# A change to a kernel

A Trainium2 kernel in raw Bass. Each change is traced through the code before it is run; then its result is given, and at the end why.

## The inputs

From the reference program:

~~~python
kernel_name = 'mk_early_fusion_embed_d1_tok_img768_r4_867a82'
~~~

The reference program's inputs, by name, type and shape:

~~~text
x: float32 [32, 3, 96, 96]
x_txt: int32 [32, 128]
L0_tok_stem_w: float32 [96, 3, 4, 4]
L0_tok_stem_b: float32 [96]
L0_tok_bn1_g: float32 [96]
L0_tok_bn1_b: float32 [96]
L0_tok_bn1_m: float32 [96]
L0_tok_bn1_v: float32 [96]
L0_tok_off_w: float32 [32, 96, 4, 4]
L0_tok_off_b: float32 [32]
L0_tok_dcn_w: float32 [192, 96, 4, 4]
L0_tok_dcn_b: float32 [192]
L0_tok_bn2_g: float32 [192]
L0_tok_bn2_b: float32 [192]
L0_tok_bn2_m: float32 [192]
L0_tok_bn2_v: float32 [192]
L0_txt_weight: float32 [50257, 192]
L0_attn_Wq: float32 [192, 192]
L0_attn_bq: float32 [192]
L0_attn_Wk: float32 [192, 192]
L0_attn_bk: float32 [192]
L0_attn_Wv: float32 [192, 192]
L0_attn_bv: float32 [192]
L0_attn_Wo: float32 [192, 192]
L0_attn_bo: float32 [192]
L0_ffn_w1: float32 [512, 192, 16]
L0_ffn_w2: float32 [192, 512, 16]
~~~

## The kernel

This version passes the check below. Parts that the changes do not touch are left out, as marked.

~~~python
from contextlib import ExitStack
import concourse.bass as bass
from concourse import mybir
ALU = mybir.AluOpType
ACT = mybir.ActivationFunctionType
F32 = mybir.dt.float32
F32R = mybir.dt.float32r
BF16 = mybir.dt.bfloat16
I32 = mybir.dt.int32
AX_X = mybir.AxisListType.X
P = 128
B = 32
D = 192
D0, D1 = 128, 64
C1 = 96
K = 4
TAPS = K * K
HS = 24
PIX = HS * HS
HO = 6
VIS = HO * HO
TXT = 128
TOK = VIS + TXT
ROWS = TOK // 2
PAIRS = B // 2
PT = 2 * TOK
ALL = B * TOK
SAMPLES = TAPS * VIS
PATCH = 3 * TAPS
ROWC = 5
PIXC = ROWC * HS
NPIXC = -(-HS // ROWC)
PADPIX = NPIXC * PIXC
LASTPIX = PIX - (NPIXC - 1) * PIXC
HEADS, DH = 12, 16
HG = HEADS // 4
KPAD = 96
HID = 512
# ... lines 39 to 43 left out
NEG = -1.0e30
SPL_SCALE = 13.0 / 32.0
# ... lines 46 to 48 left out
class Step:
    def __init__(self, engine, sem, base=0):
        self.engine, self.sem, self.base, self.n = engine, sem, base, 0
# ... lines 52 to 55 left out
    def after(self, n):
        self.engine.wait_ge(self.sem, self.base + n)
    def run(self, ins):
        self.after(self.mark(ins))
def memories(nc, stack):
    def sb(name, shape, dt=F32):
        return stack.enter_context(nc.sbuf_tensor(name, shape, dt))
    def ps(name, shape):
        return stack.enter_context(nc.psum_tensor(name, shape, F32))
    def sem(name):
        return stack.enter_context(nc.semaphore(name))
    return sb, ps, sem
def share(nc, stack, *groups):
    found = []
    for g, group in enumerate(groups):
        with ExitStack() as own:
# ... lines 72 to 77 stand in the diff
    s.run(nc.vector.tensor_scalar(std, var, EPS, None, ALU.add))
    dve.wait_ge(pow_done, 1)
    s.run(nc.vector.tensor_tensor(half, inv, inv, ALU.mult))
    s.run(nc.vector.tensor_tensor(half, half, std, ALU.mult))
    s.run(nc.vector.tensor_scalar(half, half, -0.5, 1.5, ALU.mult, ALU.add))
    s.run(nc.vector.tensor_tensor(inv, inv, half, ALU.mult))
    s.run(nc.vector.tensor_tensor(inv, inv, gamma, ALU.mult))
# ... lines 85 to 91 stand in the diff
        w = sb("stem_weights", [P, C1])
        w_rows = sb("stem_weights_by_channel", [P, KPAD + 1])
        vec = sb("norm_vectors", [P, 3, 5])
        half = sb("norm_half", [P, 3])
        std = sb("norm_std", [P, 3])
        ident = sb("stem_identity", [P, P])
        turned = ps("stem_turned", [P, 512])
        chan = ps("by_channel", [P, 2, 2, 512])
        pix = ps("by_pixel", [P, 2, 512])
# ... lines 101 to 107 left out
        vectors_in = sem("vectors_in")
        zeroed = sem("stem_zeroed")
        patch_zeroed, ones_set = sem("stem_patch_zeroed"), sem("stem_ones")
# ... lines 111 to 123 left out
        block = stack.enter_context(nc.Block())
        @block.sync
        def _(sp):
            sp.dma_start(vec[0:C1], vec_in).then_inc(vectors_in, 16)
            sp.wait_ge(zeroed, 2)
            sp.dma_start(w_rows[0:C1, 0:PATCH], stem_w).then_inc(vectors_in, 16)
            sp.dma_start(ident[:], ident_in).then_inc(vectors_in, 16)
            sp.wait_ge(ones_set, 2)
            for u in range(2):
                sp.dma_start(patch[u][0:PATCH, 0:PIX], patches[:, u, :]).then_inc(patch_in[u], 16)
            def results_out(t, u):
                sp.wait_ge(stem_read, 2 * (4 * t + u) + 2)
                sp.dma_start(pix_scr[bass.ds(4 * t + u, 1), :, :].rearrange("b p n -> p (b n)"),
                             by_pixel[u][0:PIXC, :]).then_inc(pixel_out[u], 16)
                sp.wait_ge(q_done, 4 * t + u + 1)
                sp.dma_start(txt_scr[bass.ds((4 * t + u) * TXT, TXT), :], quant[u][:, :]).then_inc(txt_out[u], 16)
            with sp.Fori(0, B // 4 - 1) as t:
                for u in range(4):
                    sp.wait_ge(stem_done, 4 * t + u + 1)
                    sp.dma_start(patch[u % 2][0:PATCH, 0:PIX],
# ... lines 144 to 149 stand in the diff
                    sp.wait_ge(stem_done, 4 * t + u + 1)
                    sp.dma_start(patch[u][0:PATCH, 0:PIX], patches[:, 4 * t + u + 2, :]).then_inc(patch_in[u], 16)
                results_out(t, u)
            for u in range(4):
                sp.wait_ge(txt_out[u], 16 * (B // 4))
                sp.wait_ge(pixel_out[u], 16 * (B // 4))
        @block.gpsimd
        def _(pool):
            pool.dma_start(idx[:, :], txt_idx).then_inc(idx_in, 16)
            pool.memset(half[:, :], -0.5).then_inc(zeroed, 1)
            pool.memset(w_rows[:, :], 0.0).then_inc(zeroed, 1)
            pool.wait_ge(zeroed, 2)
            pool.wait_ge(bn, 1)
            pool.tensor_tensor(inv[0:C1, :], std[0:C1, :], half[0:C1, :], ALU.pow).then_inc(bn_pow, 1)
            pool.wait_ge(idx_in, 16)
            for b in range(B):
                if b >= 4:
                    pool.wait_ge(q_done, b - 3)
                pool.indirect_dma_start(emb[b % 4][:, :], None, table,
                                        bass.IndirectOffsetOnAxis(idx[:, b:b + 1], 0)).then_inc(emb_in[b % 4], 16)
        @block.vector
        def _(dve):
# ... lines 172 to 175 left out
            for u in range(2):
                nc.vector.memset(patch[u][KPAD:KPAD + 1, :], 1.0).then_inc(ones_set, 1)
            dve.wait_ge(vectors_in, 48)
            fold_norms(nc, dve, s, bn_pow, vec, std, inv, half, shift)
            nc.vector.tensor_scalar(w_rows[0:C1, 0:PATCH], w_rows[0:C1, 0:PATCH], inv[0:C1, 0:1], None,
                                    ALU.mult).then_inc(w_scaled, 1)
            nc.vector.tensor_copy(w_rows[0:C1, KPAD:KPAD + 1], shift[0:C1, 0:1]).then_inc(w_scaled, 1)
            dve.wait_ge(w_turned, 1)
            nc.vector.tensor_copy(w[0:KPAD + 1, :], turned[0:KPAD + 1, 0:C1]).then_inc(w_ready, 1)
            def image(t, u, first):
                dve.wait_ge(scaled, 8 * t + 2 * u + 1)
                y = hT_all[0:C1, bass.ds((4 * t + u) * PIX, PIX)].rearrange("p (h n) -> p h n", h=2)
                nc.vector.tensor_tensor(y, chan[0:C1, u % 2, :, 0:PIX // 2], y, ALU.max).then_inc(stem_read, 1)
                dve.wait_ge(scaled, 8 * t + 2 * u + 2)
                y = by_pixel[u][0:PIXC, :]
                nc.vector.tensor_tensor(y, pix[0:PIXC, u % 2, 0:NPIXC * C1], y, ALU.max).then_inc(stem_read, 1)
# ... lines 192 to 204 left out
                nc.vector.tensor_tensor(q[:, :], e[:, :], q[:, :], ALU.add).then_inc(q_done, 1)
# ... lines 206 to 211 left out
        def _(pe):
            pe.wait_ge(w_scaled, 2)
            nc.tensor.transpose(turned[0:KPAD + 1, 0:C1], w_rows[0:C1, :], ident[0:C1, 0:C1]).then_inc(w_turned, 1)
            pe.wait_ge(w_ready, 1)
            pe.wait_ge(ones_set, 2)
            def image(t, u, first):
                pe.wait_ge(patch_in[u], 16 * t + 16)
                if not first:
                    pe.wait_ge(stem_read, 4 * t + 2 * u - 2)
                x = patch[u]
# ... lines 222 to 230 stand in the diff
                image(0, u, True)
            with pe.Fori(1, B // 2) as t:
                for u in range(2):
                    image(t, u, False)
        @block.scalar
        def _(act):
            def image(t, u, first):
                act.wait_ge(stem_done, 4 * t + u + 1)
                if not first:
                    act.wait_ge(pixel_out[u], 16 * t)
                y = hT_all[0:C1, bass.ds((4 * t + u) * PIX, PIX)].rearrange("p (h n) -> p h n", h=2)
                nc.scalar.activation(y, chan[0:C1, u % 2, :, 0:PIX // 2], ACT.Copy, scale=SLOPE).then_inc(scaled, 1)
                nc.scalar.activation(by_pixel[u][0:PIXC, :], pix[0:PIXC, u % 2, 0:NPIXC * C1], ACT.Copy,
                                     scale=SLOPE).then_inc(scaled, 1)
            for u in range(4):
                image(0, u, True)
# ... lines 247 to 281 stand in the diff
                    last = nc.tensor.matmul(acc[g * C2:(g + 1) * C2, 0:GI * VIS], w[0:C1, kk, :],
# ... lines 283 to 306 stand in the diff
        clipped = sem("sample_clipped")
        weights = sem("sample_weights")
        product = sem("sample_product")
        stored = sem("sample_stored")
# ... lines 311 to 317 stand in the diff
            for u in range(2):
                load(u, u)
            with sp.Fori(1, B // 2) as t:
                for u in range(2):
                    sp.wait_ge(dist, 2 * t + u - 1)
                    load(2 * t + u, u)
        @block.gpsimd
        def _(pool):
            def load(b, u):
                pool.dma_start(h[u][0:PIXC, :], pix_scr[bass.ds(b, 1), :, :].rearrange("b p n -> p (b n)")
                               ).then_inc(h_in[u], 16)
            for u in range(2):
                load(u, u)
            with pool.Fori(1, B // 2) as t:
                for u in range(2):
                    pool.wait_ge(product, 2 * t + u - 1)
                    load(2 * t + u, u)
        @block.vector
        def _(dve):
            def weigh(t, u, first):
                s = Step(dve, clipped, 2 * (2 * t + u))
                dve.wait_ge(dist, 2 * t + u + 1)
                s.mark(nc.vector.tensor_scalar(hx[u][0:PIXC, :], hx[u][0:PIXC, :], 1.0, 1.0, ALU.min, ALU.subtract))
                s.run(nc.vector.tensor_scalar(dy[u][0:PIXC], dy[u][0:PIXC], 1.0, 1.0, ALU.min, ALU.subtract))
                if not first:
                    dve.wait_ge(product, 2 * t + u - 1)
                nc.vector.tensor_tensor(wt[0:PIXC, u], dy[u][0:PIXC],
                                        hx[u][0:PIXC, :].rearrange("p (a n) -> p a n", a=1)
                                        .to_broadcast([PIXC, NPIXC, SAMPLES]), ALU.mult).then_inc(weights, 1)
            for u in range(2):
                weigh(0, u, True)
            with dve.Fori(1, B // 2) as t:
                for u in range(2):
# ... lines 351 to 365 stand in the diff
                act.wait_ge(product, 2 * t + u + 1)
                nc.scalar.activation(
                    samp_all[0:C1, :, bass.ds((2 * t + u) * VIS, VIS)],
                    acc[0:C1, u, :, 0:S2].rearrange("p h (k n) -> p h k n", n=VIS), ACT.Copy).then_inc(stored, 1)
            distances(0, 0, True)
            distances(0, 1, True)
            with act.Fori(1, B // 2) as t:
                for u in range(2):
                    distances(t, u, False)
                    store(t - 1, u)
            for u in range(2):
                store(B // 2 - 1, u)
        @block.tensor
        def _(pe):
            def image(t, u, first):
                pe.wait_ge(h_in[u], 16 * t + 16)
                pe.wait_ge(weights, 2 * t + u + 1)
# ... lines 383 to 413 stand in the diff
        tok_out = sem("deform_out")
# ... lines 415 to 438 stand in the diff
                for kk in range(TAPS):
                    last = nc.tensor.matmul(acc[:, t % 4, 0:D], samp_all[0:C1, kk, t * P:(t + 1) * P],
                                            w[0:C1, kk, :], start=(kk == 0), stop=(kk == TAPS - 1))
# ... lines 442 to 455 stand in the diff
                y = tok[:, t, :]
                s.run(nc.vector.tensor_tensor(y, acc[:, t % 4, 0:D], rows[:, 0, :], ALU.mult))
                s.run(nc.vector.tensor_tensor(y, y, rows[:, 1, :], ALU.add))
                s.run(nc.vector.scalar_tensor_tensor(y, y, SLOPE, y, ALU.mult, ALU.max))
                dve.sem_inc(tok_ready, 1)
def layer_stats(nc, dve, s, held, x, stats, mv, ve):
# ... lines 462 to 465 left out
    for n in range(4):
        last = s.mark(nc.vector.bn_aggr(mv[0:ROWS, n, :], stats[0:ROWS, n, :]))
    s.after(last)
    s.mark(nc.vector.tensor_scalar(ve[0:ROWS, :], mv[0:ROWS, :, 1], EPS, None, ALU.add))
def layer_rest(nc, dve, s, pow_done, pow_count, x, xn, mv, ve, rstd, tmp):
# ... lines 471 to 475 left out
    s.run(nc.vector.tensor_tensor(rstd[0:ROWS, :], rstd[0:ROWS, :], tmp[0:ROWS, :], ALU.mult))
    for n in range(4):
        last = nc.vector.tensor_scalar(xn[0:ROWS, n, 0:D], x[0:ROWS, n, :], mv[0:ROWS, n, 0:1],
                                       rstd[0:ROWS, n:n + 1], ALU.subtract, ALU.mult)
        if n < 3:
            s.mark(last)
# ... lines 482 to 488 stand in the diff
    WINDOW = ([(p, slice(65 + 32 * p, TOK)) for p in range(PIECES)] + [(2, slice(0, 17))],
              [(p, slice(0, min(49 + 32 * p, TOK - 65))) for p in range(PIECES)] + [(0, slice(TOK - 17, TOK))])
# ... lines 491 to 510 stand in the diff
        resid = [sb(f"attend_resid{u}", [P, 4, D]) for u in range(2)]
# ... lines 512 to 519 stand in the diff
        mx = sb("attend_max", [P, 2, 4, 32])
        mh = sb("attend_max_high", [P, TOK], F32R)
        mT = sb("attend_max_split", [P, TOK], F32R)
        prT = sb("attend_probs", [P, 2, HEADS, TOK])
        total = sb("attend_total", [P, SC])
        rec = sb("attend_rec", [P, SC])
        oT = sb("attend_oT", [P, HG, TOK])
        h2 = [sb(f"attend_h{u}", [P, 4, D]) for u in range(2)]
        sc = ps("scores_by_query", [P, 2, 512])
# ... lines 529 to 537 stand in the diff
        filled = [sem(f"spare_filled{i}") for i in range(2)]
# ... lines 539 to 542 left out
        inverted = sem("attend_inverted")
# ... lines 544 to 553 stand in the diff
        SPLIT0, SPLITS = 2 * HG + 1, 2 * HG + 2
# ... lines 555 to 562 left out
        def start(k):
# ... lines 564 to 571 stand in the diff
            def load(t, u):
                b = bass.ds(2 * t, 2)
                even, odd = x[u][:, 0:4:2, :], x[u][:, 1:4:2, :]
                sp.dma_start(even[0:VIS], vis[:, b, :]).then_inc(x_in[u], 16)
                sp.dma_start(even[VIS:ROWS], txt[0:rest, b, :]).then_inc(x_in[u], 16)
                sp.dma_start(odd[0:ROWS], txt[rest:TXT, b, :]).then_inc(x_in[u], 16)
# ... lines 578 to 583 left out
            sp.dma_start(w_raw[:], a["w1"].rearrange("p i (h r) o -> p (i h) (r o)", h=2)).then_inc(w1_in, 16)
# ... lines 585 to 595 left out
        def _(pool):
            pool.memset(minus_half[:, :], -0.5).then_inc(half_set, 1)
            pool.memset(mx[:], 0.0).then_inc(zeros_set, 1)
            pool.memset(ones[:], 1.0).then_inc(ones_set, 1)
            for u in range(2):
                pool.memset(va[u][:], 0.0).then_inc(zeros_set, 1)
# ... lines 602 to 610 stand in the diff
                pool.tensor_tensor(rstd[0:ROWS, :], ve[0:ROWS, :], minus_half[0:ROWS, :], ALU.pow).then_inc(pow_done, 1)
                if not (isinstance(tt, int) and tt == 0):
                    pool.wait_ge(h_ready, 2 * t - 2)
                pool.tensor_tensor(resid[u][0:ROWS], x[u][0:ROWS],
                                   bo[0:ROWS, :, :].to_broadcast([ROWS, 4, D]), ALU.add).then_inc(resid_ready, 1)
            pair(0, 0)
            pair(0, 1)
            with pool.Fori(1, PAIRS // 2) as tt:
                for u in range(2):
# ... lines 620 to 637 stand in the diff
                layer_stats(nc, dve, Step(dve, ln, LN_STEPS * (2 * tt + u)), dve_held, x[u], stats, mv, ve)
# ... lines 639 to 654 left out
            def low(at, count, dst, high, factor):
# ... lines 656 to 658 left out
                nc.vector.scalar_tensor_tensor(dst, high.bitcast(F32), factor, xb[:, bank, 0:cols], ALU.mult,
                                               ALU.add).then_inc(emptied[bank], 1)
            def low_x(t, i, at):
                bank, c = at
                dve.wait_ge(x_high, 3 * t + (1, 3)[i])
                dst, high = ((xl, xh), (xr, xr))[i]
                rows, to = ((slice(0, D0), slice(0, D0)), (slice(0, D1), slice(D1, P)))[i]
                nc.vector.tensor_tensor(dst[to, :], xb[rows, bank, 0:PT], high[rows, :].bitcast(F32),
                                        ALU.subtract).then_inc(emptied[bank], 1)
# ... lines 668 to 763 left out
            pair(PAIRS // 2 - 1, 1, more=False, more2=False)
# ... lines 765 to 774 stand in the diff
                act.wait_ge(filled[bank], c + 1)
                for dst in ((xh,), (xr, xe))[i]:
                    nc.scalar.activation(dst[0:rows, :], xb[0:rows, bank, 0:PT], ACT.Copy).then_inc(x_high, 1)
            def high(dst, at):
                bank, c = at
                act.wait_ge(filled[bank], c + 1)
                nc.scalar.activation(dst, xb[:, bank, 0:dst.shape[-1]], ACT.Copy).then_inc(split, 1)
            def sums(at):
                bank, c = at
                act.wait_ge(filled[bank], c + 1)
                nc.scalar.activation(total[:], xb[:, bank, 0:SC], ACT.Copy).then_inc(emptied[bank], 1)
# ... lines 786 to 821 left out
            pair(PAIRS // 2 - 1, 0)
# ... lines 823 to 831 stand in the diff
                    pe.wait_ge(emptied[bank], c)
# ... lines 833 to 836 left out
            def turn_x(t, i, at):
                d, rows = ((0, D0), (D0, D1))[i]
# ... lines 839 to 842 left out
                for n in range(4):
                    last = nc.tensor.transpose(xb[0:rows, bank, n * ROWS:(n + 1) * ROWS],
                                               xn[0:ROWS, n, d:d + rows], ident[0:ROWS, 0:ROWS])
                last.then_inc(filled[bank], 1)
# ... lines 847 to 855 left out
            def values(i, at):
                bank = claim(at)
                for n in range(2):
# ... lines 859 to 864 left out
                    last = nc.tensor.matmul(y, xe[0:D1 + 2, cols], wvl[0:D1 + 2, 1, :], start=False, stop=True)
# ... lines 866 to 879 left out
            def add_mask(scores, n, tiles, stop):
                for p, cols in WINDOW[n]:
                    for row, bank in tiles:
                        r = slice(32 * row, 32 * row + 32)
                        last = nc.tensor.matmul(
# ... lines 885 to 917 left out
            def mix(u, i, at, sums):
                bank = claim(at)
                for g in range(HG):
                    for c in range(2):
                        for j in range(4):
                            left = ones[0:ROWS, :] if sums else va[u][0:ROWS, 2 * i + c, 4 * g + j, :]
                            last = nc.tensor.matmul(xb[32 * j:32 * j + 32, bank, g * TOK:(g + 1) * TOK], left,
                                                    prT[0:ROWS, c, HG * j + g, :], start=(c == 0), stop=(c == 1))
                last.then_inc(filled[bank], 1)
            def project_out(at, mixed):
                bank = claim(at)
                read(mixed)
                for n in range(2):
                    for g in range(HG):
                        last = nc.tensor.matmul(xb[0:ROWS, bank, n * D:(n + 1) * D], oT[:, g, n * ROWS:(n + 1) * ROWS],
                                                wo[:, g, :], start=(g == 0), stop=(g == HG - 1))
                last.then_inc(filled[bank], 1)
            def pair(tt, u, first=False, more=True):
                t = 2 * tt + u
                v = 1 - u
                for i in range(2):
# ... lines 939 to 970 left out
                    if more:
                        if i == 0:
                            for g in range(HG):
                                project(wkh, wkl, g, use(t, K_[g]))
# ... lines 975 to 978 left out
                    mix(u, i, use(t, MIX[i]), False)
# ... lines 980 to 992 stand in the diff
            for q in range(4):
# ... lines 994 to 1003 left out
def spline_phase(nc, a, h_scr, hid_scr, out, w_raw, w1_in):
    S1 = 6
    W2X = 2 * D0
    MC = HID // P
    HALVES = 8
    RING = 4
    HALF = S1 // 2
    HC = HALF * PT
# ... lines 1012 to 1016 left out
    with ExitStack() as stack:
        sb, ps, sem = memories(nc, stack)
# ... lines 1019 to 1023 left out
        (w_low,), spare = share(nc, stack, layer1_low, layer2_spare)
        f_low, v_high, v_low, s_ = spare[0:4], spare[4:6], spare[6:8], spare[8]
        w2_split = spare[9]
        (w2,), (w_high,) = share(nc, stack, [("spline2_weights", [P, 4, 4 * CH, D], F32)],
                                 [("spline1_weights_high", [P, HALVES, HALF * HID], F32R)])
# ... lines 1029 to 1036 left out
        ident = sb("spline1_identity", [P, P])
# ... lines 1038 to 1043 left out
        acc = ps("spline1_acc", [P, MC, 512])
# ... lines 1045 to 1052 left out
        const_in, half_set, fold_set = sem("spline_const_in"), sem("spline1_half_set"), sem("spline_fold_set")
# ... lines 1054 to 1070 left out
        block = stack.enter_context(nc.Block())
# ... lines 1072 to 1138 left out
        def _(pool):
            pool.memset(minus_half[:, :], -0.5).then_inc(half_set, 1)
            for n, v in enumerate((-6.0, -4.0, -2.0)):
                pool.memset(fold[:, n:n + 1], v).then_inc(fold_set, 1)
            pool.wait_ge(half_set, 1)
            def power(t):
                pool.wait_ge(ln, LN_STEPS * t + LN_VAR)
                pool.tensor_tensor(rstd[0:ROWS, :], ve[0:ROWS, :], minus_half[0:ROWS, :], ALU.pow).then_inc(pow_done, 1)
            def double(t):
                pool.wait_ge(xn_ready, t + 1)
                pool.sem_inc(pool_held, 1)
                pool.tensor_copy(xn[0:ROWS, :, D:W2X], xn[0:ROWS, :, D0:D]).then_inc(twice, 1)
            power(0)
            double(0)
            with pool.Fori(1, PAIRS) as t:
                power(t)
                double(t)
# ... lines 1156 to 1414 left out
        def _(pe):
# ... lines 1416 to 1425 left out
            def layer1(k, first=False, more=True):
                for j in range(HALVES):
# ... lines 1428 to 1430 left out
                    for m in range(MC):
                        if j == 0 and not first:
                            pe.wait_ge(emptied, MC * (k - 1) + m + 1)
                        for r in range(HALF):
                            start, stop = j == 0 and r == 0, j == HALVES - 1 and r == HALF - 1
                            at = r * HID + m * P
                            high, low = w_high[:, j, at:at + P], w_low[:, j, at:at + P]
                            x_high, x_low = (f[j % RING][:, part * HC + r * PT:part * HC + (r + 1) * PT]
# ... lines 1439 to 1442 left out
                            last = nc.tensor.matmul(z, low, x_high, start=False, stop=stop)
# ... lines 1444 to 1448 left out
            def layer2(q, u, first=False):
                z = acc2[:, u, 0:D]
                for i in range(4):
# ... lines 1452 to 1457 left out
                    for r in range(4 * CH):
                        cols = slice(r * P, (r + 1) * P)
                        start, stop = i == 0 and r == 0, i == 3 and r == 4 * CH - 1
                        if r < CH:
                            nc.tensor.matmul(acc2[:, u, 0:2 * D], f_high[i][:, cols],
                                             w2_split[:, i, r].rearrange("p s o -> p (s o)"), start=start, stop=False)
                            last = nc.tensor.matmul(z, f_low[i][:, cols], w2_split[:, i, r, 0, :],
                                                    start=False, stop=False)
                        else:
                            cols = slice((r - CH) * P, (r - CH + 1) * P)
                            last = nc.tensor.matmul(z, f_rest[i][:, cols], w2[:, i, r, :],
                                                    start=False, stop=stop)
                    last.then_inc(f_used, 1)
            pe.wait_ge(const_in, 48)
# ... lines 1472 to 1484 left out
def program(nc, a, out):
    def scratch(name, *shape):
        return nc.dram_tensor(name, shape, F32, kind="Internal").ap()
    txt_scr = scratch("txt_scr", B * TXT, D)
    pos_scr = scratch("pos_scr", B, 2 * SAMPLES)
# ... lines 1490 to 1516 stand in the diff
    def rep(*v):
        v = np.stack([np.asarray(x) for x in v])
        return np.broadcast_to(v[None], (P,) + v.shape)
    x = np.asarray(i["x"])
    tap = np.arange(TAPS)
    at = np.arange(HO) * K
    grid = np.zeros((TAPS, 2, HO, HO), f32)
# ... lines 1524 to 1538 left out
    at = np.arange(32)[:, None, None, None] + ROWS * np.arange(2)[:, None, None] + 32 * np.arange(3)[:, None]
    dist = np.abs(at - np.arange(TOK)) * (at - ROWS * np.arange(2)[:, None, None] < ROWS)
    to = np.arange(32)[:, None, None] + 32 * np.arange(3)[:, None]
    wo = np.zeros((4, 32, HG, D), f32)
# ... lines 1543 to 1555 left out
    return {
# ... lines 1557 to 1565 left out
        "pick": np.tile(-((row % 32 == group) | (row % 32 == HG + group)).astype(f32)[..., None], (1, 1, ROWS)),
# ... lines 1567 to 1569 left out
        "mask": np.tile(np.where(dist <= 64, 0.0, NEG).astype(f32), (4, 1, 1, 1)),
        "piece": np.tile((to == np.arange(ROWS)).astype(f32), (4, 1, 1)),
# ... lines 1572 to 1577 left out
        "off_bias": np.tile(np.asarray(i["L0_tok_off_b"])[:, None], (4, 1)),
        "off_grid": np.tile(grid.reshape(2 * TAPS, VIS), (4, 8)),
# ... lines 1580 to 1593 left out
~~~

## The check

Each version is built for the chip and then run in the instruction-level simulator with its race detector on. The run must end, and the outputs must be finite and agree with the reference within bounds. A version can fail by a data race, a semaphore race, a deadlock, NaN or inf, wrong values, a read of memory that it has not written, or a refusal by the build. The simulator fills memory that was never written with NaN and refuses most reads of bytes that still belong to an earlier tile.

## Change 1, to the kernel above

~~~diff
--- before.py
+++ after.py
@@ -72,6 +72,44 @@
             keep = stack if g == len(groups) - 1 else own
             found.append([keep.enter_context(nc.sbuf_tensor(name, shape, dt)) for name, shape, dt in group])
     return found
+class Constants:
+    PIECES = 3
+    def __init__(self, nc, stack, a):
+        sb, ps, sem = memories(nc, stack)
+        self.pix_neg = sb("pixel_neg", [P, NPIXC + 1])
+        self.ident = sb("identity_all", [P, P])
+        self.rows = sb("deform_rows", [P, 2, D])
+        sizes = (("wq", HG * P), ("wk", HG * P), ("wv", D))
+        self.high = [sb(f"attend_{k}_high", [P, 2, n], F32R) for k, n in sizes]
+        self.low = [sb(f"attend_{k}_low", [P, 2, n], F32R) for k, n in sizes]
+        self.wo = sb("attend_wo", [P, HG, D])
+        self.pieceb = sb("window_piece_bf16", [P, self.PIECES, ROWS], BF16)
+        self.maskb = sb("window_mask_bf16", [P, 2, self.PIECES, TOK], BF16)
+        self.pickr = sb("attend_pick_r", [P, HG, ROWS], F32R)
+        self.minus_low = sb("attend_minus_low", [P, 2])
+        self.xe = sb("attend_x_rest_ones", [P, PT], F32R)
+        self.bo = sb("attend_bo", [P, 1, D])
+        self.offset_in, self.pixel_in, self.attend_in = sem("offset_in"), sem("pixel_in"), sem("attend_const_in")
+    def stage(self, nc, stack, a):
+        sb = memories(nc, stack)[0]
+        sizes = (("wq", HG * P), ("wk", HG * P), ("wv", D))
+        self.off_w = sb("offset_weights", [P, TAPS, 2 * TAPS])
+        self.off_bias = sb("offset_bias", [P, 1])
+        self.off_grid = sb("offset_grid", [P, 8 * VIS])
+        self.raw = [sb(f"attend_{k}", [P, 3, n]) for k, n in sizes]
+        self.rest_low = sb("attend_rest_low", [P, 1])
+        self.piece = sb("window_piece", [P, self.PIECES, ROWS])
+        self.mask = sb("window_mask", [P, 2, self.PIECES, TOK])
+        self.pick = sb("attend_pick", [P, HG, ROWS])
+        self.ones_row = sb("attend_ones_row", [P, PT])
+        self.loads = ((self.off_w[0:C1], a["off_w"], self.offset_in), (self.off_bias[:], a["off_bias"], self.offset_in),
+                      (self.off_grid[:], a["off_grid"], self.offset_in), (self.ident[:], a["identity"], self.offset_in),
+                      (self.pix_neg[0:PIXC], a["pix_neg"], self.pixel_in),
+                      *((dst[:], a[k], self.attend_in) for dst, k in
+                        ((self.raw[0], "wq"), (self.raw[1], "wk"), (self.raw[2], "wv"), (self.wo, "wo"),
+                         (self.rest_low, "rest_low"), (self.mask, "mask"), (self.piece, "piece"), (self.pick, "pick"),
+                         (self.minus_low, "minus_low"), (self.bo, "bo"))))
+        self.attend_count = 16 * (len(self.loads) - 5)
 def fold_norms(nc, dve, s, pow_done, vec, std, inv, half, shift):
     bias, gamma, beta, mean, var = (vec[0:C1, :, j] for j in range(5))
     std, inv, half, shift = (y[0:C1, :] for y in (std, inv, half, shift))
@@ -85,7 +123,7 @@
     s.run(nc.vector.tensor_tensor(shift, bias, mean, ALU.subtract))
     s.run(nc.vector.tensor_tensor(shift, shift, inv, ALU.mult))
     s.run(nc.vector.tensor_tensor(shift, shift, beta, ALU.add))
-def stem_phase(nc, patches, stem_w, vec_in, ident_in, inv, shift, hT_all, pix_scr, txt_idx, table, txt_scr):
+def stem_phase(nc, c, patches, stem_w, vec_in, ident_in, inv, shift, hT_all, pix_scr, txt_idx, table, txt_scr):
     with ExitStack() as stack:
         sb, ps, sem = memories(nc, stack)
         patch = [sb(f"patch{u}", [P, PADPIX]) for u in range(2)]
@@ -144,6 +182,8 @@
                                  patches[:, bass.ds(4 * t + u + 2, 1), :].rearrange("p b n -> p (b n)")
                                  ).then_inc(patch_in[u % 2], 16)
                     results_out(t, u)
+            for dst, src, done in c.loads:
+                sp.dma_start(dst, src).then_inc(done, 16)
             for u in range(4):
                 t = B // 4 - 1
                 if u < 2:
@@ -222,9 +262,9 @@
                 for h in range(2):
                     nc.tensor.matmul(chan[0:C1, u, h, 0:PIX // 2], w[0:KPAD + 1, :],
                                      x[0:KPAD + 1, h * PIX // 2:(h + 1) * PIX // 2], start=True, stop=True)
-                for c in range(NPIXC):
-                    last = nc.tensor.matmul(pix[0:PIXC, u, c * C1:(c + 1) * C1],
-                                            x[0:KPAD + 1, c * PIXC:(c + 1) * PIXC], w[0:KPAD + 1, :],
+                for part in range(NPIXC):
+                    last = nc.tensor.matmul(pix[0:PIXC, u, part * C1:(part + 1) * C1],
+                                            x[0:KPAD + 1, part * PIXC:(part + 1) * PIXC], w[0:KPAD + 1, :],
                                             start=True, stop=True)
                 last.then_inc(stem_done, 1)
             for u in range(2):
@@ -247,35 +287,46 @@
             with act.Fori(1, B // 4) as t:
                 for u in range(4):
                     image(t, u, False)
-def offset_phase(nc, off_w, off_vec, grid, hT_all, pos_scr):
+def offset_phase(nc, c, inv, shift, hT_all, pos_scr):
     GI = 8
     NG = B // GI
     C2 = 2 * TAPS
     with ExitStack() as stack:
         sb, ps, sem = memories(nc, stack)
-        w = sb("offset_weights", [P, TAPS, C2])
-        bias = sb("offset_bias", [P, 1])
-        base = sb("offset_grid", [P, GI * VIS])
+        w, bias, base = c.off_w, c.off_bias, c.off_grid
+        ones = sb("deform_ones", [P, P])
+        diag = sb("deform_diagonal", [P, 4, C1])
+        spread = ps("deform_spread", [P, 512])
         pos = sb("offset_pos", [P, GI * VIS])
         acc = ps("offset_acc", [P, 512])
-        weights_in = sem("offset_weights_in")
+        ones_set = sem("deform_ones_set")
+        w_high, attend_ready = sem("attend_w_high"), sem("attend_consts")
+        diag_ready, spread_ready, rows_ready = sem("deform_diagonal"), sem("deform_spread"), sem("deform_rows")
         conv_done = sem("offset_conv_done")
         pos_ready = sem("offset_pos_ready")
         pos_out = sem("offset_pos_out")
         block = stack.enter_context(nc.Block())
         @block.sync
         def _(sp):
-            sp.dma_start(w[0:C1, :, :], off_w).then_inc(weights_in, 16)
-            sp.dma_start(bias[:, :], off_vec).then_inc(weights_in, 16)
-            sp.dma_start(base[:, :], grid).then_inc(weights_in, 16)
             sp.wait_ge(pos_ready, 1)
             for g in range(NG):
                 sp.dma_start(pos_scr[g * GI:(g + 1) * GI, :].rearrange("b (c n) -> c b n", n=VIS),
                              pos[g * C2:(g + 1) * C2, :].rearrange("c (b n) -> c b n", n=VIS)).then_inc(pos_out, 16)
             sp.wait_ge(pos_out, 16 * NG)
+        @block.scalar
+        def _(act):
+            act.wait_ge(c.attend_in, c.attend_count)
+            for raw, high, low in zip(c.raw, c.high, c.low):
+                nc.scalar.activation(high[:], raw[:, 0:2, :], ACT.Copy).then_inc(w_high, 1)
+                nc.scalar.activation(low[:, 1, :], raw[:, 2, :], ACT.Copy).then_inc(w_high, 1)
+        @block.gpsimd
+        def _(pool):
+            pool.memset(ones[:], 1.0).then_inc(ones_set, 1)
+            pool.wait_ge(ones_set, 1)
+            pool.memset(c.ones_row[D1:P, :], 1.0).then_inc(ones_set, 1)
         @block.tensor
         def _(pe):
-            pe.wait_ge(weights_in, 48)
+            pe.wait_ge(c.offset_in, 64)
             taps = hT_all[0:C1, :].rearrange("p (b i r j s) -> p r s b i j", b=B, i=HO, r=K, j=HO, s=K)
             for kk in range(TAPS):
                 for g in range(NG):
@@ -283,24 +334,49 @@
                                             taps[:, kk // K, kk % K, g * GI:(g + 1) * GI],
                                             start=(kk == 0), stop=(kk == TAPS - 1))
             last.then_inc(conv_done, 1)
+            pe.wait_ge(ones_set, 1)
+            pe.wait_ge(diag_ready, 4)
+            for j in range(4):
+                last = nc.tensor.matmul(spread[:, j * C1:(j + 1) * C1], ones[0:C1, :], diag[0:C1, j, :],
+                                        start=True, stop=True)
+            last.then_inc(spread_ready, 1)
         @block.vector
         def _(dve):
-            dve.wait_ge(weights_in, 48)
+            dve.wait_ge(c.offset_in, 64)
+            for j in range(4):
+                of = (inv, shift)[j // 2]
+                nc.vector.tensor_scalar(diag[0:C1, j, :], c.ident[0:C1, 0:C1], of[0:C1, j % 2 + 1:j % 2 + 2], None,
+                                        ALU.mult).then_inc(diag_ready, 1)
+            dve.wait_ge(ones_set, 2)
+            nc.vector.tensor_copy(c.xe[D1:P, :], c.ones_row[D1:P, :]).then_inc(attend_ready, 1)
+            dve.wait_ge(c.attend_in, c.attend_count)
+            nc.vector.tensor_copy(c.pieceb[:], c.piece[:]).then_inc(attend_ready, 1)
+            nc.vector.tensor_copy(c.maskb[:], c.mask[:]).then_inc(attend_ready, 1)
+            nc.vector.tensor_copy(c.pickr[:], c.pick[:]).then_inc(attend_ready, 1)
+            for n, (raw, high, low) in enumerate(zip(c.raw, c.high, c.low)):
+                dve.wait_ge(w_high, 2 * n + 2)
+                nc.vector.tensor_tensor(low[:, 0, :], raw[:, 0, :], high[:, 0, :].bitcast(F32),
+                                        ALU.subtract).then_inc(attend_ready, 1)
+                nc.vector.scalar_tensor_tensor(low[:, 1, :], low[:, 1, :].bitcast(F32), c.rest_low[:, 0:1], raw[:, 2, :],
+                                               ALU.mult, ALU.add).then_inc(attend_ready, 1)
             dve.wait_ge(conv_done, 1)
             nc.vector.scalar_tensor_tensor(pos[:, :], acc[:, 0:GI * VIS], bias[:, 0:1], base[:, :],
                                            ALU.add, ALU.add).then_inc(pos_ready, 1)
-def sample_phase(nc, pos_scr, pix_neg, pix_scr, samp_all):
+            dve.wait_ge(spread_ready, 1)
+            nc.vector.tensor_copy(c.rows[:], spread[:, 0:2 * D].rearrange("p (j d) -> p j d", j=2)
+                                  ).then_inc(rows_ready, 1)
+            dve.wait_ge(rows_ready, 1)
+def sample_phase(nc, c, pos_scr, pix_scr, samp_all):
     S2 = SAMPLES // 2
     with ExitStack() as stack:
         sb, ps, sem = memories(nc, stack)
-        neg = sb("pixel_neg", [P, NPIXC + 1])
+        neg = c.pix_neg
         pos = [sb(f"sample_pos{u}", [P, 2 * SAMPLES]) for u in range(2)]
         h = [sb(f"sample_h{u}", [P, NPIXC * C1]) for u in range(2)]
         hx = [sb(f"hat_x{u}", [P, SAMPLES]) for u in range(2)]
         dy = [sb(f"dist_y{u}", [P, NPIXC, SAMPLES]) for u in range(2)]
         wt = sb("hat_weights", [P, 2, NPIXC, SAMPLES])
         acc = ps("sample_acc", [P, 2, 2, 512])
-        const_in = sem("pixel_in")
         pos_in = [sem(f"sample_pos_in{u}") for u in range(2)]
         h_in = [sem(f"sample_h_in{u}") for u in range(2)]
         dist = sem("sample_dist")
@@ -311,7 +387,6 @@
         block = stack.enter_context(nc.Block())
         @block.sync
         def _(sp):
-            sp.dma_start(neg[0:PIXC, :], pix_neg).then_inc(const_in, 16)
             def load(b, u):
                 sp.dma_start(pos[u][0:PIXC, :], pos_scr[bass.ds(b, 1), :].rearrange("a n -> (a n)")
                              .partition_broadcast(PIXC)).then_inc(pos_in[u], 16)
@@ -351,15 +426,15 @@
                     weigh(t, u, False)
         @block.scalar
         def _(act):
-            act.wait_ge(const_in, 16)
+            act.wait_ge(c.pixel_in, 16)
             def distances(t, u, first):
                 p = pos[u][0:PIXC, :].rearrange("p (k a n) -> p a k n", k=TAPS, a=2)
                 act.wait_ge(pos_in[u], 16 * t + 16)
                 if not first:
                     act.wait_ge(weights, 2 * t + u - 1)
-                for c in range(NPIXC):
-                    nc.scalar.activation(dy[u][0:PIXC, c, :].rearrange("p (k n) -> p k n", k=TAPS), p[:, 0],
-                                         ACT.Abs, bias=neg[0:PIXC, c:c + 1])
+                for part in range(NPIXC):
+                    nc.scalar.activation(dy[u][0:PIXC, part, :].rearrange("p (k n) -> p k n", k=TAPS), p[:, 0],
+                                         ACT.Abs, bias=neg[0:PIXC, part:part + 1])
                 nc.scalar.activation(hx[u][0:PIXC, :].rearrange("p (k n) -> p k n", k=TAPS), p[:, 1],
                                      ACT.Abs, bias=neg[0:PIXC, NPIXC:NPIXC + 1]).then_inc(dist, 1)
             def store(t, u):
@@ -383,31 +458,24 @@
                 if not first:
                     pe.wait_ge(stored, 2 * t + u - 1)
                 for half in range(2):
-                    for c in range(NPIXC):
-                        rows = PIXC if c < NPIXC - 1 else LASTPIX
-                        last = nc.tensor.matmul(acc[0:C1, u, half, 0:S2], h[u][0:rows, c * C1:(c + 1) * C1],
-                                                wt[0:rows, u, c, half * S2:(half + 1) * S2],
-                                                start=(c == 0), stop=(c == NPIXC - 1))
+                    for part in range(NPIXC):
+                        rows = PIXC if part < NPIXC - 1 else LASTPIX
+                        last = nc.tensor.matmul(acc[0:C1, u, half, 0:S2], h[u][0:rows, part * C1:(part + 1) * C1],
+                                                wt[0:rows, u, part, half * S2:(half + 1) * S2],
+                                                start=(part == 0), stop=(part == NPIXC - 1))
                 last.then_inc(product, 1)
             for u in range(2):
                 image(0, u, True)
             with pe.Fori(1, B // 2) as t:
                 for u in range(2):
                     image(t, u, False)
-def deform_phase(nc, dcn_w, ident_in, inv, shift, samp_all, vis_scr):
+def deform_phase(nc, c, dcn_w, samp_all, vis_scr):
     with ExitStack() as stack:
         sb, ps, sem = memories(nc, stack)
         w = sb("deform_weights", [P, TAPS, D])
-        ident = sb("deform_identity", [P, P])
-        ones = sb("deform_ones", [P, P])
-        diag = sb("deform_diagonal", [P, 4, C1])
-        rows = sb("deform_rows", [P, 2, D])
-        spread = ps("deform_spread", [P, 512])
+        dcn_in = sem("deform_in")
         tok = sb("deform_tokens", [P, VT, D])
         acc = ps("deform_acc", [P, 4, 512])
-        vectors_in = sem("deform_in")
-        ident_here, ones_set = sem("deform_identity_in"), sem("deform_ones_set")
-        diag_ready, spread_ready, rows_ready = sem("deform_diagonal"), sem("deform_spread"), sem("deform_rows")
         product = sem("deform_product")
         step = sem("deform_step")
         tok_ready = sem("deform_ready")
@@ -415,24 +483,14 @@
         block = stack.enter_context(nc.Block())
         @block.sync
         def _(sp):
-            sp.dma_start(ident[:], ident_in).then_inc(ident_here, 16)
-            sp.dma_start(w[0:C1, :, :], dcn_w).then_inc(vectors_in, 16)
+            sp.dma_start(w[0:C1, :, :], dcn_w).then_inc(dcn_in, 16)
             for t in range(VT):
                 sp.wait_ge(tok_ready, t + 1)
                 sp.dma_start(vis_scr[t * P:(t + 1) * P, :], tok[:, t, :]).then_inc(tok_out, 16)
             sp.wait_ge(tok_out, 16 * VT)
-        @block.gpsimd
-        def _(pool):
-            pool.memset(ones[:], 1.0).then_inc(ones_set, 1)
         @block.tensor
         def _(pe):
-            pe.wait_ge(ones_set, 1)
-            pe.wait_ge(diag_ready, 4)
-            for j in range(4):
-                last = nc.tensor.matmul(spread[:, j * C1:(j + 1) * C1], ones[0:C1, :], diag[0:C1, j, :],
-                                        start=True, stop=True)
-            last.then_inc(spread_ready, 1)
-            pe.wait_ge(vectors_in, 16)
+            pe.wait_ge(dcn_in, 16)
             for t in range(VT):
                 if t >= 4:
                     pe.wait_ge(step, 3 * (t - 4) + 1)
@@ -442,14 +500,7 @@
                 last.then_inc(product, 1)
         @block.vector
         def _(dve):
-            dve.wait_ge(ident_here, 16)
-            for j in range(4):
-                of = (inv, shift)[j // 2]
-                nc.vector.tensor_scalar(diag[0:C1, j, :], ident[0:C1, 0:C1], of[0:C1, j % 2 + 1:j % 2 + 2], None,
-                                        ALU.mult).then_inc(diag_ready, 1)
-            dve.wait_ge(spread_ready, 1)
-            nc.vector.tensor_copy(rows[:], spread[:, 0:2 * D].rearrange("p (j d) -> p j d", j=2)).then_inc(rows_ready, 1)
-            dve.wait_ge(rows_ready, 1)
+            rows = c.rows
             s = Step(dve, step)
             for t in range(VT):
                 dve.wait_ge(product, t + 1)
@@ -482,7 +533,7 @@
     return last
 LN_VAR = 9
 LN_STEPS = 16
-def attend_phase(nc, a, vis_scr, txt_scr, h_scr, w_raw, w1_in):
+def attend_phase(nc, c, a, vis_scr, txt_scr, h_scr, w_raw, w1_in):
     SCALE = DH ** -0.5
     SC = HG * TOK
     PIECES = 3
@@ -491,20 +542,9 @@
     NX = 18
     with ExitStack() as stack:
         sb, ps, sem = memories(nc, stack)
-        wq, wk, wv = (sb(f"attend_{k}", [P, 3, n]) for k, n in (("wq", HG * P), ("wk", HG * P), ("wv", D)))
-        wqh, wkh, wvh = (sb(f"attend_{k}_high", [P, 2, n], F32R) for k, n in (("wq", HG * P), ("wk", HG * P), ("wv", D)))
-        wql, wkl, wvl = (sb(f"attend_{k}_low", [P, 2, n], F32R) for k, n in (("wq", HG * P), ("wk", HG * P), ("wv", D)))
-        rest_low = sb("attend_rest_low", [P, 1])
-        wo = sb("attend_wo", [P, HG, D])
-        bo = sb("attend_bo", [P, 1, D])
-        ident = sb("attend_identity", [P, P])
-        piece = sb("window_piece", [P, PIECES, ROWS])
-        pieceb = sb("window_piece_bf16", [P, PIECES, ROWS], BF16)
-        mask = sb("window_mask", [P, 2, PIECES, TOK])
-        maskb = sb("window_mask_bf16", [P, 2, PIECES, TOK], BF16)
-        pick = sb("attend_pick", [P, HG, ROWS])
-        pickr = sb("attend_pick_r", [P, HG, ROWS], F32R)
-        minus_low = sb("attend_minus_low", [P, 2])
+        (wqh, wkh, wvh), (wql, wkl, wvl) = c.high, c.low
+        wo, ident, pieceb, maskb = c.wo, c.ident, c.pieceb, c.maskb
+        pickr, minus_low, xe, bo = c.pickr, c.minus_low, c.xe, c.bo
         minus_half = sb("attend_half", [P, 4])
         ones = sb("attend_ones", [P, 32])
         x = [sb(f"attend_x{u}", [P, 4, D]) for u in range(2)]
@@ -512,8 +552,7 @@
         xn = sb("attend_xn", [P, 4, D])
         stats, mv = sb("attend_stats", [P, 4, 6]), sb("attend_mv", [P, 4, 2])
         ve, rstd, tmp = (sb(f"attend_{k}", [P, 4]) for k in ("ve", "rstd", "tmp"))
-        xh, xl, xr, xe = (sb(f"attend_x_{k}", [P, PT], F32R) for k in ("high", "low", "rest", "rest_ones"))
-        ones_row = sb("attend_ones_row", [P, PT])
+        xh, xl, xr = (sb(f"attend_x_{k}", [P, PT], F32R) for k in ("high", "low", "rest"))
         qh = sb("attend_q_high", [P, HG, PT], F32R)
         q1, k1, k2 = ([sb(f"attend_{k}{u}", [P, HG, PT], F32R) for u in range(2)] for k in ("q1_", "k1_", "k2_"))
         va = [sb(f"attend_v{u}", [P, 4, HEADS, 32]) for u in range(2)]
@@ -529,9 +568,9 @@
         tp = ps("scores_by_key", [P, 4, 512])
         xb = ps("attend_spare", [P, 2, 512])
         dve_held, pe_held = sem("attend_dve_held"), sem("attend_pe_held")
-        const_in, consts, half_set = sem("attend_const_in"), sem("attend_consts"), sem("attend_half_set")
+        half_set = sem("attend_half_set")
         zeros_set, ones_set = sem("attend_zeros"), sem("attend_ones")
-        w_high, w_low, x_high = sem("attend_w_high"), sem("attend_w_low"), sem("attend_x_high")
+        x_high = sem("attend_x_high")
         x_in = [sem(f"attend_x_in{u}") for u in range(2)]
         resid_ready = sem("attend_resid_ready")
         ln, pow_done, xn_ready = sem("attend_ln"), sem("attend_pow"), sem("attend_xn_ready")
@@ -544,10 +583,6 @@
         h_ready = sem("attend_h_ready")
         h_out = [sem(f"attend_h_out{u}") for u in range(2)]
         block = stack.enter_context(nc.Block())
-        loads = ((wq, a["wq"]), (wk, a["wk"]), (wv, a["wv"]), (wo, a["wo"]), (bo, a["bo"]), (ident, a["identity"]),
-                 (mask, a["mask"]), (piece, a["piece"]), (pick, a["pick"]), (minus_low, a["minus_low"]),
-                 (rest_low, a["rest_low"]))
-        CONSTS = 16 * len(loads)
         X, Q, K_, V = (0, 1), (3, 4, 5), (8, 9, 10), (13, 16)
         Y, SUM, MAX, MIX = (2, 12), (6, 14), (7, 15), (11, 17)
         START = dict(X=(0, 1), Q=(2, 3, 4), K=(5, 6, 7), V=(8, 9), MAX=10)
@@ -564,8 +599,6 @@
             return k % 2, k // 2
         @block.sync
         def _(sp):
-            for dst, src in loads:
-                sp.dma_start(dst[:], src).then_inc(const_in, 16)
             vis = vis_scr.rearrange("(b v) d -> v b d", v=VIS)
             txt = txt_scr.rearrange("(b v) d -> v b d", v=TXT)
             rest = ROWS - VIS
@@ -602,9 +635,6 @@
             pool.wait_ge(half_set, 1)
             pool.wait_ge(zeros_set, 3)
             pool.wait_ge(ones_set, 1)
-            pool.memset(ones_row[D1:P, :], 1.0).then_inc(ones_set, 1)
-            pool.wait_ge(ones_set, 2)
-            pool.wait_ge(const_in, CONSTS)
             def pair(tt, u):
                 t = 2 * tt + u
                 pool.wait_ge(ln, LN_STEPS * t + LN_VAR)
@@ -620,18 +650,6 @@
                     pair(tt, u)
         @block.vector
         def _(dve):
-            dve.wait_ge(const_in, CONSTS)
-            nc.vector.tensor_copy(pieceb[:], piece[:]).then_inc(consts, 1)
-            nc.vector.tensor_copy(maskb[:], mask[:]).then_inc(consts, 1)
-            nc.vector.tensor_copy(pickr[:], pick[:]).then_inc(consts, 1)
-            dve.wait_ge(ones_set, 2)
-            nc.vector.tensor_copy(xe[D1:P, :], ones_row[D1:P, :]).then_inc(consts, 1)
-            for n, (raw, high, low_) in enumerate(((wq, wqh, wql), (wk, wkh, wkl), (wv, wvh, wvl))):
-                dve.wait_ge(w_high, 2 * n + 2)
-                nc.vector.tensor_tensor(low_[:, 0, :], raw[:, 0, :], high[:, 0, :].bitcast(F32),
-                                        ALU.subtract).then_inc(w_low, 1)
-                nc.vector.scalar_tensor_tensor(low_[:, 1, :], low_[:, 1, :].bitcast(F32), rest_low[:, 0:1], raw[:, 2, :],
-                                               ALU.mult, ALU.add).then_inc(w_low, 1)
             dve.wait_ge(zeros_set, 3)
             def norm_in(tt, u):
                 dve.wait_ge(x_in[u], 48 * tt + 48)
@@ -765,10 +783,6 @@
             residual(1, 1, use(PAIRS, Y[0]))
         @block.scalar
         def _(act):
-            act.wait_ge(const_in, CONSTS)
-            for raw, high_, low_ in ((wq, wqh, wql), (wk, wkh, wkl), (wv, wvh, wvl)):
-                nc.scalar.activation(high_[:], raw[:, 0:2, :], ACT.Copy).then_inc(w_high, 1)
-                nc.scalar.activation(low_[:, 1, :], raw[:, 2, :], ACT.Copy).then_inc(w_high, 1)
             def turned(i, at):
                 bank, c = at
                 rows = (D0, D1)[i]
@@ -823,9 +837,7 @@
             pair(PAIRS // 2 - 1, 1, more=False)
         @block.tensor
         def _(pe):
-            pe.wait_ge(const_in, CONSTS)
-            pe.wait_ge(consts, 4)
-            pe.wait_ge(ones_set, 2)
+            pe.wait_ge(ones_set, 1)
             def claim(at):
                 bank, c = at
                 if not (isinstance(c, int) and c == 0):
@@ -980,13 +992,10 @@
             for j in range(2):
                 turn_x(0, j, start(START["X"][j]))
             read(*(start(START["X"][j]) for j in range(2)))
-            pe.wait_ge(w_low, 2)
             for g in range(HG):
                 project(wqh, wql, g, start(START["Q"][g]))
-            pe.wait_ge(w_low, 4)
             for g in range(HG):
                 project(wkh, wkl, g, start(START["K"][g]))
-            pe.wait_ge(w_low, 6)
             for i in range(2):
                 values(i, start(START["V"][i]))
             read(start(START["K"][1]), start(START["K"][2]))
@@ -1490,27 +1499,31 @@
     pix_scr = scratch("pix_scr", B, PIXC, NPIXC * C1)
     vis_scr = scratch("vis_scr", B * VIS, D)
     h_scr = scratch("h_scr", ALL, D)
-    tokens(nc, a, txt_scr, pos_scr, pix_scr, vis_scr)
     hid_scr = scratch("hid_scr", P, HID // P, ALL)
     with ExitStack() as stack:
         sb, ps, sem = memories(nc, stack)
         w1_in = sem("spline1_w_in")
-        with nc.sbuf_tensor("spline1_weights_raw", [P, 8, 3 * HID], F32) as w_raw:
-            attend_phase(nc, a, vis_scr, txt_scr, h_scr, w_raw, w1_in)
+        with ExitStack() as early:
+            w_raw = memories(nc, early)[0]("spline1_weights_raw", [P, 8, 3 * HID])
+            c = Constants(nc, early, a)
+            tokens(nc, c, a, txt_scr, pos_scr, pix_scr, vis_scr)
+            attend_phase(nc, c, a, vis_scr, txt_scr, h_scr, w_raw, w1_in)
         spline_phase(nc, a, h_scr, hid_scr, out.rearrange("b n d -> (b n) d"), w_raw, w1_in)
-def tokens(nc, a, txt_scr, pos_scr, pix_scr, vis_scr):
+def tokens(nc, c, a, txt_scr, pos_scr, pix_scr, vis_scr):
     with ExitStack() as outer:
         sb = memories(nc, outer)[0]
         inv, shift = sb("norm_scale", [P, 3]), sb("norm_shift", [P, 3])
         with ExitStack() as stack:
+            c.stage(nc, stack, a)
             hT_all = memories(nc, stack)[0]("stem_by_channel", [P, B * PIX])
-            stem_phase(nc, a["patches"], a["stem_w"], a["norm_vec"], a["identity"], inv, shift, hT_all, pix_scr,
+            stem_phase(nc, c, a["patches"], a["stem_w"], a["norm_vec"], a["identity"], inv, shift, hT_all, pix_scr,
                        a["txt_idx"], a["table"], txt_scr)
-            offset_phase(nc, a["off_w"], a["off_bias"], a["off_grid"], hT_all, pos_scr)
+            offset_phase(nc, c, inv, shift, hT_all, pos_scr)
         with ExitStack() as stack:
-            samp_all = memories(nc, stack)[0]("samples", [P, TAPS, B * VIS])
-            sample_phase(nc, pos_scr, a["pix_neg"], pix_scr, samp_all)
-            deform_phase(nc, a["dcn_w"], a["identity"], inv, shift, samp_all, vis_scr)
+            sb, ps, sem = memories(nc, stack)
+            samp_all = sb("samples", [P, TAPS, B * VIS])
+            sample_phase(nc, c, pos_scr, pix_scr, samp_all)
+            deform_phase(nc, c, a["dcn_w"], samp_all, vis_scr)
 def layouts(i):
     import numpy as np
     f32 = np.float32
~~~

### Trace

**1. The diff, hunk by hunk.**
- New class `Constants`: 3 semaphores (`offset_in`, `pixel_in`, `attend_in`) and long-lived SBUF buffers; `stage` adds raw copies and `loads`.
- `stem_phase`: gets `c`; SP issues `c.loads` after its loop; PE loop variable `c` becomes `part`.
- `offset_phase`: takes weights from `c`; adds `ones`, `diag`, PSUM `spread`; ACT and Pool blocks are new; DVE converts attend constants and makes `c.rows`.
- `sample_phase`: `neg = c.pix_neg`, wait on `c.pixel_in`; renames to `part`.
- `deform_phase`: loses diagonal and spread work, reads `c.rows`.
- `attend_phase`: loses its loads, conversions, and waits on `const_in`, `consts`, `w_low`; PE waits `ones_set` 1 instead of 2.
- `program` and `tokens`: `w_raw` and `c` now live through all token phases.

**2. Space in the sample phase.** `w_raw` is 8·1536·4 = 49152 bytes per partition, now present here too. The long-lived constants, with HG=3, ROWS=82, TOK=164, PT=328:
- `pix_neg` 24, identity 512, rows 1536: 2072.
- high 3072+3072+1536 = 7680, low 7680, `wo` 2304: running sum 19736.
- `pieceb` 492, `maskb` 1968, `pickr` 984, `minus_low` 8, `xe` 1312, `bo` 768: sum 25268.

Add `inv` and `shift`, 24: 49152+25268+24 = 74444. `samp_all` is 16·1152·4 = 73728, giving 148172. Sample buffers: `pos` 9216, `h` 3840, `hx` 4608, `dy` 2·5·576·4 = 23040, `wt` 23040; sum 63744. The total is 211916. The Trainium skill's SBUF page gives about 208 KiB usable after the 16 KiB carveout, 212992 bytes. That leaves about 1,000. Rounding small tensors up to 32 bytes adds about 116, still inside. It fits, but a larger hidden reservation of the builder would break it.

**3. Space elsewhere.** Stage buffers: `off_w` 2048, bias 4, grid 1152, raw 4608+4608+2304 = 11520, `rest_low` 4, piece 984, mask 3936, pick 984, `ones_row` 1312; sum 21944. With `hT_all` 73728 the common stem/offset total is 74444+21944+73728 = 170116. Stem adds at least 4800 (patches), 7680 (four `by_pixel`), about 6144 (embedding and quant, if fp32) and 1496 of small ones, near 190 KB; some declarations are left out, but over 22 KB of slack remains. Offset adds 512+1536+1152. Deform is 148172+12288+6912 = 167372. Attend loses the raw copies (about 20 KB with piece, mask, pick and ones) and gains only 1560 bytes. PSUM in offset is two banks.

**4. Load counts.** `loads` has 4 offset entries, 1 pixel entry, 10 attend entries: 15. `attend_count = 16 * (15 - 5)` = 160, exactly ten DMAs. `c.offset_in` is waited at 64 (4 DMAs), `c.pixel_in` at 16. Every wait is for the full total, so the warning about two DMAs sharing a semaphore does not bite. No second value of these semaphores is awaited.

**5. DMAs crossing the stem block's end.** Does anything reuse their destinations early? Stage is entered in the stack that encloses both stem and offset, and `Constants` in `early`. ACT and DVE in offset wait for 160, PE and DVE for 64. Only `pix_neg` may be in flight past offset; it is in `early`, and ACT waits `c.pixel_in` before the first `bias=neg`. `w1_in` already crosses from attend into spline the same way. Closed.

**6. Offset on ACT and DVE.** ACT increments `w_high` twice per weight, to 2, 4, 6; DVE waits `2 * n + 2` for n = 0, 1, 2. `high[:, 0]` and `low[:, 1]` are both written by then. The DVE subtract writes `low[:, 0]`, the next op rewrites `low[:, 1]`; the two are disjoint, so no same-engine hazard. The raw tensors arrived under the 160 wait.

**7. Offset on Pool.** `ones` makes `ones_set` 1, Pool waits for 1, then `ones_row[D1:P]` makes 2. PE needs 1, DVE needs 2 before copying to `c.xe[D1:P]`. The increments are serialized, so neither threshold can be met by the wrong memset.

**8. The spread.** DVE waits `offset_in` 64 before reading `c.ident`, and increments `diag_ready` four times. PE, after the convolution, waits 1 and 4, then writes 4·96 = 384 columns of `spread`. DVE may read `acc` meanwhile: is it a collision? `acc` and `spread` are each `[P, 512]` fp32, a full 2 KiB bank, so they are different banks. `start=True` four times in one bank accumulates nothing. DVE reads `spread` only after `spread_ready`. No cycle: PE's convolution needs only the loads, DVE's early part needs only loads, Pool and ACT, and SP needs `pos_ready` from DVE.

**9. Unawaited `attend_ready`.** Nobody waits on its ten increments. Are the writes visible in attend, and are the raw reads over before `samp_all` takes their bytes? The block exit must order engine work. The printed sample phase shows this: the last `stored` increments of ACT have no waiter, yet deform's PE reads `samp_all` after only its weight wait. The same boundary orders DVE's and ACT's accesses here, `c.rows` among them, and `wo`, `bo` and `minus_low` follow through the 160 waits before that boundary.

**10. Attend's weaker PE wait.** Formerly `ones_set` 2 implied `zeros_set` 3, since Pool waited for it. Now 1 may be met before the `va` memsets finish. Could a later write of `va` race them? DVE still does `dve.wait_ge(zeros_set, 3)` before `norm_in`, and Pool's `pow` comes after its own zeros wait. PE's first work is `turn_x` on `xn`, which depends on DVE's normalization; its exact wait is among the left-out lines of unchanged code. ACT's first printed act is a wait on `filled`. The ordering is therefore carried by the data chain. PE's use of `ones` is covered by the wait for 1, and `xe[D1:P]` survives because ACT writes only `dst[0:rows]`, rows 64.

**11. Names and placement.** The `c` parameter would have been shadowed by `for c`; all printed such loops where `c` matters are renamed, and attend's inner uses are local to nested functions. `w_raw` is the first SBUF allocation in `early`, as it was in its old `with`, so its address for spline does not move, and constants unwind before it. The moved tensors and semaphores that share a name (`deform_rows`, `deform_diagonal`, `deform_spread`) did so in the original deform phase.

**12. Weighing.** No step leads to a failure. The riskiest new access is reading converted constants in attend with no local wait, closed by the offset waits for 160 plus the block boundary of step 9. The tightest point is sample space, 211916 bytes of about 208 KiB. The residual risk is a refusal for space, then an ordering lost with the removed attend waits. The forecast is a pass.

Verdict before the run: it passes the check (chance of passing: 82 in 100).

### Result

The version passed the check. It also gave the right result on a Trainium2 chip.

## Why change 1 passed

A near version failed with a data race:

~~~text
RaceCondition: Serialization hazard (Pool instruction with Q7 core 4 writing SBUF partitions 64-79 then Pool instruction with Q7 core 0 writing SBUF partitions 64-79): the earlier instruction is Pool instruction #42 and engine Pool is only synchronized with Pool instructions through #41 when the current instruction issues; two Q7 cores both reading, or both writing, the same 16 SBUF partitions at the same time can corrupt data and hang the Pool engine (seen on trn2 hardware). Make the Pool engine wait for the earlier instruction's completion before it issues the current one.
Earlier instruction:
[cut]
~~~

From that version to this one:

~~~diff
--- before.py
+++ after.py
@@ -323,4 +323,5 @@
         def _(pool):
             pool.memset(ones[:], 1.0).then_inc(ones_set, 1)
+            pool.wait_ge(ones_set, 1)
             pool.memset(c.ones_row[D1:P, :], 1.0).then_inc(ones_set, 1)
         @block.tensor
~~~

The place where the near version breaks is the new Pool block in `offset_phase`. `pool.memset(ones[:], 1.0)` starts at partition 0, so core 4 writes partitions 64-79. `pool.memset(c.ones_row[D1:P, :], 1.0)` starts at partition 64, and its cores are counted from there, so core 0 writes the same 64-79. The tensors differ, but the partitions coincide.

The rule comes from the message: two Q7 cores both writing the same 16 partitions at once can corrupt data and hang Pool, and Pool must wait for the earlier completion. The GPSIMD page of the Trainium skill adds that consecutive Pool instructions are not a barrier between cores.

Here `pool.wait_ge(ones_set, 1)` stands between the two memsets, and the first one's `then_inc(ones_set, 1)` satisfies it. The near version lacks exactly that line. Its message names core 4, then core 0, on partitions 64-79, which matches this pair.

Before the change, `attend_phase` held the `ones_row` memset behind `pool.wait_ge(ones_set, 1)`. The move had to carry such a wait along. The version passed both the simulator and a chip run. The near version on a chip: not run.

The trace in hindsight. The forecast was right, but the deciding place was closed only in part. Step 7 found the deciding wait and used it for semaphore thresholds; it never compared the start partitions of the two memsets, so the Q7 core overlap went unseen.

Step 3 rounds high in "about 20 KB with piece, mask, pick and ones": 11520+4+984+3936+984+1312 = 18740 bytes, which does not change its conclusion. The other sums recount correctly, 211916 included.

Step 9 inferred the block boundary's ordering from the code's shape, and step 10 rested partly on left-out lines for PE's wait before `turn_x`. The pass settles the doubts about sample space and the removed attend waits for the simulator; the chip run gave right values.

To carry over. When Pool memsets are moved or placed side by side, compare their start partitions: if these differ and the ranges overlap, different Q7 cores can serve the same 16 partitions even for separate tensors, so check for a wait on the first one's completion between them.
